# A change to a kernel

A Trainium2 kernel in Tile. Each change is traced through the code before it is run; then its result is given, and at the end why.

## The inputs

From the reference program:

~~~python
kernel_name = 'mk_seq_preln_d1_jaxref_r4_29c9e0'
_drawn_inputs = setup_inputs
def setup_inputs(seed: int=0):
    np.random.seed(seed)
    _w = jnp.asarray
    def _L0_attn_setup():
        import jax, jax.numpy as jnp
        import numpy as np
        NUM_HEADS = 16
        def _l2_normalize_complex(z):
            n = jnp.sqrt(jnp.sum(jnp.abs(z) ** 2, axis=-1, keepdims=True))
            return z / n
        key = jax.random.key(seed)
        k1, k2, k3, k4 = jax.random.split(key, 4)
        B, S, D = (4, 1024, 512)
        scale = 1.0 / np.sqrt(D)
        return {'x': jax.random.normal(k1, (B, S, D), dtype=jnp.float32), 'W_q': jax.random.normal(k2, (D, D), dtype=jnp.float32) * scale, 'W_kv': jax.random.normal(k3, (D, D), dtype=jnp.float32) * scale, 'W_o': jax.random.normal(k4, (D, D), dtype=jnp.float32) * scale}
    _L0_attn_in = _L0_attn_setup()
    def _L0_ffn_setup():
        import jax, jax.numpy as jnp
        import numpy as np
        B, S, H, I = (1, 64, 512, 1536)
        def _quantized_matmul(x, w, scale):
            wq = w.astype(jnp.float8_e4m3fn).astype(x.dtype)
            y = jnp.einsum('bsi,io->bso', x, wq)
            return y * scale
        key = jax.random.key(seed)
        ks = jax.random.split(key, 7)
        return {'x': jax.random.normal(ks[0], (B, S, H), dtype=jnp.float32), 'gate_w': jax.random.normal(ks[1], (H, I), dtype=jnp.float32) * 0.02, 'up_w': jax.random.normal(ks[2], (H, I), dtype=jnp.float32) * 0.02, 'down_w': jax.random.normal(ks[3], (I, H), dtype=jnp.float32) * 0.02, 'gate_scale': jax.random.uniform(ks[4], (I,), dtype=jnp.float32, minval=0.5, maxval=1.5), 'up_scale': jax.random.uniform(ks[5], (I,), dtype=jnp.float32, minval=0.5, maxval=1.5), 'down_scale': jax.random.uniform(ks[6], (H,), dtype=jnp.float32, minval=0.5, maxval=1.5)}
    _L0_ffn_in = _L0_ffn_setup()
    _d = {'L0_attn_x': _L0_attn_in['x'], 'L0_attn_W_q': _L0_attn_in['W_q'], 'L0_attn_W_kv': _L0_attn_in['W_kv'], 'L0_attn_W_o': _L0_attn_in['W_o'], 'L0_ffn_gate_w': _L0_ffn_in['gate_w'], 'L0_ffn_up_w': _L0_ffn_in['up_w'], 'L0_ffn_down_w': _L0_ffn_in['down_w'], 'L0_ffn_gate_scale': _L0_ffn_in['gate_scale'], 'L0_ffn_up_scale': _L0_ffn_in['up_scale'], 'L0_ffn_down_scale': _L0_ffn_in['down_scale']}
    _x0 = _d['L0_attn_x']
    _d['L0_attn_x'] = jax.random.normal(jax.random.fold_in(jax.random.key(seed), 1), (4, 512, 512), dtype=_x0.dtype)
    del _x0
    return _d
def setup_inputs(seed=0):
    import zlib
    import numpy as np
    out = dict(_drawn_inputs(seed))
    spreads = {}
    factors = {}
    for name, (base, spread) in spreads.items():
        noise = np.random.default_rng([zlib.crc32(name.encode()), seed]).standard_normal(out[name].shape)
        drawn = base * np.exp(spread * noise) if base else spread * noise
        out[name] = jnp.asarray(drawn.astype(out[name].dtype))
    for name, factor in factors.items():
        out[name] = (out[name] * factor).astype(out[name].dtype)
    return out
~~~

## The kernel

This version passes the check below.

~~~python
from contextlib import ExitStack
import concourse.bass as bass
import concourse.tile as tile
from concourse import mybir
from concourse._compat import with_exitstack
F32 = mybir.dt.float32
I32 = mybir.dt.int32
F32R = mybir.dt.float32r
AF = mybir.ActivationFunctionType
ALU = mybir.AluOpType
AX = mybir.AxisListType
PSUM = bass.MemoryType.PSUM
P = 128
HD = 32
HK = HD // 2
EPS = 1e-5
E4M3_MIN_NORMAL = 2.0**-6
E4M3_OVERFLOW = 464.0
ROUNDER = 1.5 * 2.0**20
DOWN = 2.0**-40
HUGE = 2.0**127
@with_exitstack
def tile_fft_attention_then_fp8_ffn(
    ctx: ExitStack,
    tc: tile.TileContext,
    x: bass.AP,
    w_q: bass.AP,
    w_kv: bass.AP,
    w_oT: bass.AP,
    gate_w: bass.AP,
    up_w: bass.AP,
    down_w: bass.AP,
    gate_scale: bass.AP,
    up_scale: bass.AP,
    down_scale: bass.AP,
    tables: bass.AP,
    out: bass.AP,
):
    nc = tc.nc
    B, S, D = x.shape
    FF = gate_w.shape[1]
    H = D // HD
    KC = D // P
    MC = FF // P
    TC = S // P
    NB = FF // S
    ctx.enter_context(tc.manual_schedule())
    const = ctx.enter_context(tc.tile_pool(name="const", bufs=1))
    big = ctx.enter_context(tc.tile_pool(name="big", bufs=6))
    work = ctx.enter_context(tc.tile_pool(name="work", bufs=2))
    ps = ctx.enter_context(tc.tile_pool(name="ps", bufs=2, space=PSUM))
    dram = ctx.enter_context(tc.tile_pool(name="dram", bufs=1, space=bass.MemoryType.DRAM))
    chunks = [(b, c) for b in range(B) for c in range(TC)]
    N = len(chunks)
    tab = const.tile([P, 4, P], F32, name="tab")
    nc.sync.dma_start(tab[:, :2, :], tables[:, :2, :])
    fwd, ident, inv, tri = (tab[:, i, :] for i in range(4))
    xt = {}
    def load_x(i):
        b, c = chunks[i]
        t = work.tile([P, D], F32, tag="x", name=f"x_{b}_{c}", bufs=6)
        nc.sync.dma_start(t, x[b, c * P : (c + 1) * P, :])
        xt[i] = t
    def big_tile(name, dtype=F32):
        return big.tile([P, KC, D], dtype, tag="big", name=name)
    raw = []
    for i, w in enumerate((w_q, w_kv, w_oT)):
        t = big_tile(f"raw{i}")
        for j in range(KC):
            nc.sync.dma_start(t[:, j, :], w[j * P : (j + 1) * P, :])
            if (i, j) == (0, 1):
                load_x(0)
        raw.append(t)
        if i == 0:
            load_x(1)
        elif i == 1:
            nc.sync.dma_start(tab[:, 2:, :], tables[:, 2:, :])
            load_x(2)
    gus = const.tile([P, 2, MC], F32, name="gus")
    dsc = const.tile([P, D], F32, name="dsc")
    nc.scalar.dma_start(gus[:, 0, :], gate_scale)
    nc.scalar.dma_start(gus[:, 1, :], up_scale)
    nc.scalar.dma_start(dsc, down_scale.partition_broadcast(P))
    over = const.tile([P, 1], F32, name="over")
    nc.gpsimd.memset(over, -E4M3_OVERFLOW * DOWN * HUGE)
    table = const.tile([P, 1], F32, name="table")
    nc.gpsimd.memset(table, 0.0)
    nc.scalar.activation(table, table, AF.Silu)
    nhalf = const.tile([P, H], F32, name="nhalf")
    nc.gpsimd.memset(nhalf, -0.5)
    tri_r = const.tile([P, P], F32R, name="tri_r")
    wg = const.tile([P, KC, FF], F32R, name="wg")
    wu = const.tile([P, KC, FF], F32R, name="wu")
    wd = const.tile([P, MC, D], F32R, name="wd")
    y_all = dram.tile([B, TC, P, D], F32, name="y_all")
    wq = big_tile("wq")
    wkv = big_tile("wkv")
    wo = big_tile("wo")
    def fold_in(w, r):
        pw = [ps.tile([P, D], F32, tag="acc", name=f"pw{i}", bufs=4) for i in range(KC)]
        for j in range(KC):
            for i in range(KC):
                nc.tensor.matmul(
                    pw[i][:, j * P : (j + 1) * P],
                    lhsT=r[:, j, i * P : (i + 1) * P],
                    rhs=fwd,
                    start=True,
                    stop=True,
                )
        for i in range(KC):
            (nc.scalar.copy, nc.vector.tensor_copy)[i % 2](w[:, i, :], pw[i])
    def fold_out(w, r):
        for j in range(KC):
            pw = ps.tile([P, D], F32, tag="acc", name="pw", bufs=4)
            nc.tensor.matmul(pw, lhsT=inv, rhs=r[:, j, :], start=True, stop=True)
            nc.scalar.copy(w[:, j, :], pw)
    U1 = 12
    QN = 1024
    QH = QN // D
    units = []
    for n in range(NB):
        for dst, src in ((wg, gate_w), (wu, up_w), (wd, down_w)):
            for k in range(0, KC, QH):
                if src is down_w:
                    to = dst[:, n * KC + k : n * KC + k + QH, :]
                else:
                    to = dst[:, k : k + QH, n * D : (n + 1) * D]
                units.append((to, src, n, k))
    staged = {}
    quant = {}
    def load_unit(u):
        _, src, n, k = units[u]
        if k == 0:
            t = big_tile("rawf")
            if src is down_w:
                rows = src[n * KC * P : (n + 1) * KC * P, :]
            else:
                rows = src[:, n * D : (n + 1) * D]
            nc.sync.dma_start(t, rows.rearrange("(k p) n -> p k n", p=P))
            staged[u] = staged[u + 1] = t
    def quant_abs(u):
        if u >= len(units):
            return
        k = units[u][3]
        w = staged[u][:, k : k + QH, :]
        a = work.tile([P, QH, D], F32, tag="qa", name=f"qa_{u}")
        nc.scalar.activation(a, w, AF.Abs, scale=DOWN)
        quant[u] = (w, a)
    def quant_step(u):
        if u not in quant:
            return
        w, a = quant[u]
        m = work.tile([P, QH, D], F32, tag="qm", name=f"qm_{u}", bufs=1)
        nc.vector.tensor_scalar(
            m.bitcast(I32), a.bitcast(I32), 0x7F800000, None, ALU.bitwise_and
        )
        if u < U1:
            nc.scalar.activation(a, a, AF.Identity, scale=HUGE, bias=over)
        else:
            nc.gpsimd.tensor_scalar(a, a, -E4M3_OVERFLOW * DOWN, HUGE, ALU.add, ALU.mult)
        quant[u] = (w, a, m)
    def quant_floor(u):
        if u in quant:
            _, a, m = quant[u]
            nc.vector.scalar_tensor_tensor(m, a, E4M3_MIN_NORMAL * DOWN, m, ALU.max, ALU.max)
    def quant_round(u, part=None):
        if u in quant:
            w, a, m = quant[u]
            if part != 1:
                nc.vector.scalar_tensor_tensor(a, m, ROUNDER / DOWN, w, ALU.mult, ALU.add)
            if part != 0:
                nc.vector.scalar_tensor_tensor(
                    units[u][0], m, -ROUNDER / DOWN, a, ALU.mult, ALU.add
                )
    def stats(src, name):
        st = work.tile([P, 6], F32, tag="st6", name=f"st_{name}", bufs=3)
        nc.vector.bn_stats(st, src)
        mv = work.tile([P, 2], F32, tag="mv", name=f"mv_{name}", bufs=5)
        nc.vector.bn_aggr(mv, st)
        rstd = work.tile([P, 1], F32, tag="rstd", name=f"rstd_{name}", bufs=5)
        nc.vector.tensor_scalar(rstd, mv[:, 1:2], EPS, None, ALU.add)
        nc.gpsimd.tensor_tensor(rstd, rstd, nhalf[:, 0:1], ALU.pow)
        return mv, rstd
    def normed(src, mv_rstd, name):
        mv, rstd = mv_rstd
        xn = work.tile([P, D], F32, tag="xn", name=f"xn_{name}", bufs=3)
        nc.vector.tensor_scalar(xn, src, mv[:, 0:1], rstd, ALU.subtract, ALU.mult)
        return xn
    def transpose(src, name):
        pt = ps.tile([P, KC, P], F32, tag="tp", name=f"pt_{name}")
        for k in range(KC):
            nc.tensor.transpose(pt[:, k, :], src[:, k * P : (k + 1) * P], ident)
        return pt
    def heads(t):
        return t.rearrange("p (h f) -> p h f", f=HD)
    st_x, xns, xnTs, pqs, sss, rns, qns, kns, carries, cums, qvs, qvTs, pos = (
        {} for _ in range(13)
    )
    def nm(i):
        return "%d_%d" % chunks[i]
    def x_stats(i):
        st_x[i] = stats(xt[i], f"a{nm(i)}")
    def x_norm(i):
        xns[i] = normed(xt[i], st_x.pop(i), f"a{nm(i)}")
    def x_transpose(i):
        pt = transpose(xns.pop(i), f"a{nm(i)}")
        xnTs[i] = work.tile([P, KC, P], F32, tag="T", name=f"xnT_{nm(i)}", bufs=3)
        nc.scalar.copy(xnTs[i], pt)
    def spectrum(i, j):
        if j == 1:
            pqs[i] = {}
        pq = ps.tile([P, D], F32, tag="acc", name=f"pq{j}_{nm(i)}", bufs=4)
        w = (wq, wkv)[j]
        for k in range(KC):
            nc.tensor.matmul(
                pq, lhsT=xnTs[i][:, k, :], rhs=w[:, k, :], start=k == 0, stop=k == KC - 1
            )
        pqs[i][j] = pq
    def squares(i, j):
        sq = work.tile([P, D], F32, tag="tmp", name=f"sq{j}_{nm(i)}")
        nc.scalar.activation(sq, pqs[i][j], AF.Square)
        ss = work.tile([P, H], F32, tag=f"ss{j}", name=f"ss{j}_{nm(i)}")
        nc.vector.tensor_reduce(ss, heads(sq), AX.X, ALU.add)
        sss[i, j] = ss
    def norms(i, j):
        rns[i, j] = work.tile([P, H], F32, tag=f"rn{j}", name=f"rn{j}_{nm(i)}")
        nc.gpsimd.tensor_tensor(rns[i, j], sss.pop((i, j)), nhalf, ALU.pow)
    def scaled(i, j, t):
        nc.vector.tensor_tensor(
            heads(t),
            heads(pqs[i][j]),
            rns[i, j].unsqueeze(2).to_broadcast([P, H, HD]),
            ALU.mult,
        )
    def k_scaled(i):
        kn = work.tile([P, D], F32, tag="kn", name=f"kn_{nm(i)}")
        scaled(i, 1, kn)
        if i in carries:
            row = carries.pop(i)
            nc.vector.tensor_tensor(kn[:1, :], kn[:1, :], row, ALU.add)
        kh = work.tile([P, D], F32R, tag="kh", name=f"kh_{nm(i)}", bufs=3)
        kl = work.tile([P, D], F32R, tag="kl", name=f"kl_{nm(i)}", bufs=3)
        nc.scalar.copy(kh, kn)
        kns[i] = (kn, kh, kl)
    def k_low(i):
        kn, kh, kl = kns[i]
        nc.vector.tensor_tensor(kl, kn, kh.bitcast(F32), ALU.subtract)
    def q_scaled(i):
        qns[i] = work.tile([P, D], F32, tag="qn", name=f"qn_{nm(i)}")
        scaled(i, 0, qns[i])
    def running(i):
        cum = ps.tile([P, D], F32, tag="b", name=f"cum_{nm(i)}")
        for n, v in enumerate(kns[i][1:]):
            nc.tensor.matmul(cum, lhsT=tri_r, rhs=v, start=n == 0, stop=n == 1)
        cums[i] = cum
    def carry(i):
        if chunks[i][1] + 1 < TC:
            end = work.tile([P, D], F32, tag="end", name=f"end_{nm(i)}")
            nc.scalar.copy(end[P - 32 :, :], cums[i][P - 32 :, :])
            row = work.tile([1, D], F32, tag="row", name=f"row_{nm(i)}")
            nc.scalar.dma_start(row, end[P - 1 :, :])
            carries[i + 1] = row
    def products(i):
        qn, cum = qns.pop(i), cums.pop(i)
        qv = work.tile([P, D], F32, tag="qv", name=f"qv_{nm(i)}")
        cross = work.tile([P, D], F32, tag="cross", name=f"cross_{nm(i)}", bufs=1)
        qh, ch, xh = heads(qn), heads(cum), heads(cross)
        nc.vector.tensor_tensor(qv, qn, cum, ALU.mult)
        nc.vector.tensor_tensor(xh[:, :, :HK], qh[:, :, :HK], ch[:, :, HK:], ALU.mult)
        nc.vector.tensor_tensor(xh[:, :, HK:], qh[:, :, HK:], ch[:, :, :HK], ALU.mult)
        qvs[i] = (qv, cross)
    def combined(i):
        qv, cross = qvs[i]
        vh, xh = heads(qv), heads(cross)
        nc.gpsimd.tensor_tensor(
            vh[:, :, 1:HK], vh[:, :, 1:HK], vh[:, :, HK + 1 :], ALU.subtract
        )
        nc.gpsimd.tensor_tensor(
            vh[:, :, HK + 1 :], xh[:, :, 1:HK], xh[:, :, HK + 1 :], ALU.add
        )
    def v_transpose(i):
        pt = transpose(qvs.pop(i)[0], f"v{nm(i)}")
        qvTs[i] = work.tile([P, KC, P], F32, tag="T", name=f"qvT_{nm(i)}", bufs=3)
        nc.scalar.copy(qvTs[i], pt)
    def project(i):
        po = ps.tile([P, D], F32, tag="b", name=f"po_{nm(i)}")
        qvT = qvTs.pop(i)
        for k in range(KC):
            nc.tensor.matmul(
                po, lhsT=qvT[:, k, :], rhs=wo[:, k, :], start=k == 0, stop=k == KC - 1
            )
        pos[i] = po
    def finish(i):
        b, c = chunks[i]
        y = xt.pop(i)
        nc.vector.tensor_tensor(y, pos.pop(i), y, ALU.add)
        nc.sync.dma_start(y_all[b, c], y)
    ys, yhs, yls, st_y = {}, {}, {}, {}
    def load_y(b):
        ys[b] = big_tile(f"ys_{b}")
        nc.sync.dma_start(ys[b], y_all[b].rearrange("c p d -> p c d"))
    def y_stats(b, c):
        st_y[b, c] = stats(ys[b][:, c, :], f"f{b}_{c}")
    def y_norm(b, c):
        if c == 0:
            yhs[b] = big_tile(f"yh_{b}", F32R)
            yls[b] = big_tile(f"yl_{b}", F32R)
        xns["y", b, c] = normed(ys[b][:, c, :], st_y.pop((b, c)), f"f{b}_{c}")
    def y_transpose(b, c):
        pt = transpose(xns.pop(("y", b, c)), f"f{b}_{c}")
        s = slice(c * P, (c + 1) * P)
        hi, lo = yhs[b][:, :, s], yls[b][:, :, s]
        nc.scalar.copy(hi, pt)
        nc.vector.tensor_tensor(lo, pt, hi.bitcast(F32), ALU.subtract)
    def ffn(b, on_pe, between, behind):
        yh, yl = yhs.pop(b), yls.pop(b)
        y = ys.pop(b)
        fused = {}
        pd = []
        for m in range(MC + 1):
            if m < MC:
                pgu = []
                for j, w in enumerate((wg, wu)):
                    p = ps.tile([P, S], F32, tag="b", name=f"gu{j}_{b}_{m}")
                    for k in range(KC):
                        for v in (yh, yl):
                            nc.tensor.matmul(
                                p,
                                lhsT=w[:, k, m * P : (m + 1) * P],
                                rhs=v[:, k, :],
                                start=k == 0 and v is yh,
                                stop=k == KC - 1 and v is yl,
                            )
                    pgu.append(p)
                    if j == 0:
                        on_pe(m, 0)
                g = work.tile([P, S], F32, tag="tmp", name=f"g_{b}_{m}")
                nc.scalar.activation(g, pgu[0], AF.Silu, scale=gus[:, 0, m : m + 1])
                f = work.tile([P, S], F32, tag="qn", name=f"f_{b}_{m}")
                nc.vector.scalar_tensor_tensor(
                    f, pgu[1], gus[:, 1, m : m + 1], g, ALU.mult, ALU.mult
                )
                fh = work.tile([P, S], F32R, tag="kh", name=f"fh_{b}_{m}", bufs=3)
                fl = work.tile([P, S], F32R, tag="kl", name=f"fl_{b}_{m}", bufs=3)
                nc.scalar.copy(fh, f)
                between(m)
                nc.vector.tensor_tensor(fl, f, fh.bitcast(F32), ALU.subtract)
                fused[m] = (fh, fl)
                on_pe(m, 1)
            last = b == B - 1
            if last and m == MC - 2:
                ready = []
            elif last and m == MC - 1:
                ready = [m - 2]
            elif last and m == MC:
                ready = [m - 2, m - 1]
            else:
                ready = [m - 1] if m > 0 else []
            for c in range(TC if ready else 0):
                if m == 1:
                    pd.append(ps.tile([P, D], F32, tag="acc", name=f"pd_{b}_{c}", bufs=4))
                for n in ready:
                    for v in fused[n]:
                        nc.tensor.matmul(
                            pd[c],
                            lhsT=v[:, c * P : (c + 1) * P],
                            rhs=wd[:, n, :],
                            start=n == 0 and v is fused[n][0],
                            stop=n == MC - 1 and v is fused[n][1],
                        )
            if m < MC:
                behind(m)
        for c in range(TC):
            o = work.tile([P, D], F32, tag="x", name=f"o_{b}_{c}", bufs=6)
            nc.vector.tensor_tensor(o, pd[c], dsc, ALU.mult)
            add = nc.vector if b == B - 1 and c % 2 else nc.gpsimd
            add.tensor_tensor(o, o, y[:, c, :], ALU.add)
            nc.sync.dma_start(out[b, c * P : (c + 1) * P, :], o)
    def pair(n):
        return range(2 * n, 2 * n + 2) if 0 <= n < TC // 2 else ()
    def at(f, i, *more):
        if 0 <= i < N:
            f(i, *more)
    x_stats(0)
    x_norm(0)
    fold_in(wq, raw[0])
    x_transpose(0)
    x_stats(1)
    x_norm(1)
    x_stats(2)
    fold_in(wkv, raw[1])
    nc.vector.tensor_copy(tri_r, tri)
    turn = [0] + list(range(2, U1 + 1))
    for i in range(N):
        u = turn.index(i) if i in turn else None
        at(spectrum, i, 1)
        if i == 0:
            load_unit(0)
            fold_out(wo, raw[2])
            squares(0, 1)
            quant_abs(0)
        if i == N - 6:
            load_y(0)
        at(finish, i - 3)
        at(load_x, i + 3)
        at(k_scaled, i - 1)
        if u:
            quant_step(u)
        at(k_low, i - 1)
        if i == 1:
            quant_floor(0)
            quant_round(0)
        at(x_norm, i + 2)
        if i > 0:
            squares(i, 1)
        at(norms, i, 1)
        at(x_transpose, i + 1)
        if i != 2:
            at(v_transpose, i - 2)
        for c in pair(i - (N - 4)):
            y_stats(0, c)
        at(q_scaled, i - 1)
        at(spectrum, i, 0)
        if i == 2:
            v_transpose(0)
        if u:
            quant_floor(u)
        squares(i, 0)
        for c in pair(i - (N - 2)):
            y_transpose(0, c)
        at(running, i - 1)
        at(carry, i - 1)
        for c in pair(i - (N - 3)):
            y_norm(0, c)
        at(products, i - 1)
        at(combined, i - 1)
        if u == 0:
            quant_step(0)
        norms(i, 0)
        at(x_stats, i + 3)
        if u:
            quant_round(u)
        if i + 1 in turn:
            u = turn.index(i + 1)
            load_unit(u)
            quant_abs(u)
        at(project, i - 2)
    for u in range(U1, len(units)):
        load_unit(u)
    finish(N - 3)
    k_scaled(N - 1)
    k_low(N - 1)
    q_scaled(N - 1)
    parts = []
    for u in range(U1, len(units)):
        parts += [(quant_step, u), (quant_floor, u), (quant_round, u, 0), (quant_round, u, 1)]
    def next_part():
        if parts:
            f, *of = parts.pop(0)
            if f is quant_step:
                quant_abs(of[0])
            f(*of)
    for b in range(B):
        def on_pe(m, part, b=b):
            if part == 0:
                if b == 0 and m < 2:
                    v_transpose(N - 2 + m)
                if b == 0 and m == 1:
                    finish(N - 2)
                return
            if b == 0 and m == 0:
                running(N - 1)
                products(N - 1)
                combined(N - 1)
                project(N - 2)
            if b + 1 < B and m >= MC - 2:
                for c in pair(m - (MC - 2)):
                    y_transpose(b + 1, c)
        def between(m, b=b):
            if b == 0 and m > 0:
                next_part()
        def behind(m, b=b):
            if b == 0:
                if m == 1:
                    project(N - 1)
                    finish(N - 1)
                for _ in range(2 if m > 0 else 1):
                    next_part()
            if b + 1 < B:
                if m == 4:
                    load_y(b + 1)
                for c in pair(m - (MC - 3)):
                    y_norm(b + 1, c)
                for c in pair(m - (MC - 4)):
                    y_stats(b + 1, c)
        ffn(b, on_pe, between, behind)
def _tables():
    import numpy as np
    n = np.arange(HD)[:, None]
    k = np.arange(1, HK)[None, :]
    a = 2.0 * np.pi * ((n * k) % HD) / HD
    one, alt = np.ones((HD, 1)), 1.0 - 2.0 * (n % 2)
    rt = 1.0 / np.sqrt(HD)
    fwd = np.concatenate([one * rt, np.cos(a) / 4, alt * rt, np.sin(a) / 4], axis=1)
    inv = np.concatenate([one, np.cos(a), alt, np.sin(a)], axis=1) / HD
    t = np.zeros((P, 4, P), np.float32)
    t[:, 0] = np.kron(np.eye(P // HD), fwd)
    t[:, 1] = np.eye(P)
    t[:, 2] = np.kron(np.eye(P // HD), inv)
    t[:, 3] = np.triu(np.ones((P, P)))
    return t
def kernel(**inputs):
    import numpy as np
    import concourse.bacc as bacc
    from concourse.bass_utils import run_bass_kernel_spmd
    def chunked(v):
        return np.ascontiguousarray(np.asarray(v).reshape(-1, P).T)
    given = {k: np.asarray(v) for k, v in inputs.items()}
    sent = {
        "x": given["L0_attn_x"],
        "w_q": given["L0_attn_W_q"],
        "w_kv": given["L0_attn_W_kv"],
        "w_oT": given["L0_attn_W_o"].T,
        "gate_w": given["L0_ffn_gate_w"],
        "up_w": given["L0_ffn_up_w"],
        "down_w": given["L0_ffn_down_w"],
        "gate_scale": chunked(given["L0_ffn_gate_scale"]),
        "up_scale": chunked(given["L0_ffn_up_scale"]),
        "down_scale": given["L0_ffn_down_scale"],
        "tables": _tables(),
    }
    nc = bacc.Bacc("TRN2", target_bir_lowering=False, num_devices=1)
    arrays, args = {}, []
    for name, a in sent.items():
        a = np.ascontiguousarray(a)
        arrays[f"in_{name}"] = a
        args.append(
            nc.dram_tensor(f"in_{name}", a.shape, mybir.dt.from_np(a.dtype), kind="ExternalInput").ap()
        )
    args.append(nc.dram_tensor("out_0", given["L0_attn_x"].shape, F32, kind="ExternalOutput").ap())
    with tile.TileContext(nc) as tc:
        tile_fft_attention_then_fp8_ffn(tc, *args)
    r = run_bass_kernel_spmd(nc, [arrays], core_ids=[0])
    return r.results[0]["out_0"]
~~~

## The check

Each version is built for the chip and then run in the instruction-level simulator with its race detector on. The run must end, and the outputs must be finite and agree with the reference within bounds. A version can fail by a data race, a semaphore race, a deadlock, NaN or inf, wrong values, a read of memory that it has not written, or a refusal by the build. The simulator fills memory that was never written with NaN and refuses most reads of bytes that still belong to an earlier tile. Tile gives a tile its slot at its first write; tiles of one tag take their slots in the order in which the code first writes them, while other ready work may be reordered; a deadlock over slots is found when the kernel is built.

## Change 1, to the kernel above

~~~diff
--- before.py
+++ after.py
@@ -24,6 +24,7 @@
     ctx: ExitStack,
     tc: tile.TileContext,
     x: bass.AP,
+    xT: bass.AP,
     w_q: bass.AP,
     w_kv: bass.AP,
     w_oT: bass.AP,
@@ -55,7 +56,10 @@
     tab = const.tile([P, 4, P], F32, name="tab")
     nc.sync.dma_start(tab[:, :2, :], tables[:, :2, :])
     fwd, ident, inv, tri = (tab[:, i, :] for i in range(4))
-    xt = {}
+    xt, xTs = {}, {}
+    def load_xT(i):
+        xTs[i] = work.tile([P, KC, P], F32, tag="xT", name=f"xT_{i}", bufs=4)
+        nc.sync.dma_start(xTs[i], xT[i])
     def load_x(i):
         b, c = chunks[i]
         t = work.tile([P, D], F32, tag="x", name=f"x_{b}_{c}", bufs=6)
@@ -64,18 +68,18 @@
     def big_tile(name, dtype=F32):
         return big.tile([P, KC, D], dtype, tag="big", name=name)
     raw = []
-    for i, w in enumerate((w_q, w_kv, w_oT)):
+    for i, w in enumerate((w_kv, w_q, w_oT)):
         t = big_tile(f"raw{i}")
         for j in range(KC):
             nc.sync.dma_start(t[:, j, :], w[j * P : (j + 1) * P, :])
-            if (i, j) == (0, 1):
-                load_x(0)
+            if (i, j) == (0, 0):
+                nc.sync.dma_start(tab, tables)
         raw.append(t)
-        if i == 0:
-            load_x(1)
-        elif i == 1:
-            nc.sync.dma_start(tab[:, 2:, :], tables[:, 2:, :])
-            load_x(2)
+        if i < 2:
+            load_xT(i)
+            load_x(i)
+    load_xT(2)
+    load_x(2)
     gus = const.tile([P, 2, MC], F32, name="gus")
     dsc = const.tile([P, D], F32, name="dsc")
     nc.scalar.dma_start(gus[:, 0, :], gate_scale)
@@ -93,9 +97,16 @@
     wu = const.tile([P, KC, FF], F32R, name="wu")
     wd = const.tile([P, MC, D], F32R, name="wd")
     y_all = dram.tile([B, TC, P, D], F32, name="y_all")
+    wkv = big_tile("wkv")
     wq = big_tile("wq")
-    wkv = big_tile("wkv")
     wo = big_tile("wo")
+    def centered(r, j):
+        t = r[:, j, :]
+        st = work.tile([P, 6], F32, tag="st6", name=f"st_w{j}", bufs=3)
+        nc.vector.bn_stats(st, t)
+        mv = work.tile([P, 2], F32, tag="mv", name=f"mv_w{j}", bufs=5)
+        nc.vector.bn_aggr(mv, st)
+        nc.vector.tensor_scalar(t, t, mv[:, 0:1], None, ALU.subtract)
     def fold_in(w, r):
         pw = [ps.tile([P, D], F32, tag="acc", name=f"pw{i}", bufs=4) for i in range(KC)]
         for j in range(KC):
@@ -193,19 +204,13 @@
         return pt
     def heads(t):
         return t.rearrange("p (h f) -> p h f", f=HD)
-    st_x, xns, xnTs, pqs, sss, rns, qns, kns, carries, cums, qvs, qvTs, pos = (
-        {} for _ in range(13)
+    st_x, xns, pqs, sss, rns, qns, kns, carries, cums, qvs, qvTs, pos = (
+        {} for _ in range(12)
     )
     def nm(i):
         return "%d_%d" % chunks[i]
     def x_stats(i):
         st_x[i] = stats(xt[i], f"a{nm(i)}")
-    def x_norm(i):
-        xns[i] = normed(xt[i], st_x.pop(i), f"a{nm(i)}")
-    def x_transpose(i):
-        pt = transpose(xns.pop(i), f"a{nm(i)}")
-        xnTs[i] = work.tile([P, KC, P], F32, tag="T", name=f"xnT_{nm(i)}", bufs=3)
-        nc.scalar.copy(xnTs[i], pt)
     def spectrum(i, j):
         if j == 1:
             pqs[i] = {}
@@ -213,12 +218,12 @@
         w = (wq, wkv)[j]
         for k in range(KC):
             nc.tensor.matmul(
-                pq, lhsT=xnTs[i][:, k, :], rhs=w[:, k, :], start=k == 0, stop=k == KC - 1
+                pq, lhsT=xTs[i][:, k, :], rhs=w[:, k, :], start=k == 0, stop=k == KC - 1
             )
         pqs[i][j] = pq
     def squares(i, j):
         sq = work.tile([P, D], F32, tag="tmp", name=f"sq{j}_{nm(i)}")
-        nc.scalar.activation(sq, pqs[i][j], AF.Square)
+        nc.scalar.activation(sq, pqs[i][j], AF.Square, scale=st_x[i][1])
         ss = work.tile([P, H], F32, tag=f"ss{j}", name=f"ss{j}_{nm(i)}")
         nc.vector.tensor_reduce(ss, heads(sq), AX.X, ALU.add)
         sss[i, j] = ss
@@ -226,10 +231,12 @@
         rns[i, j] = work.tile([P, H], F32, tag=f"rn{j}", name=f"rn{j}_{nm(i)}")
         nc.gpsimd.tensor_tensor(rns[i, j], sss.pop((i, j)), nhalf, ALU.pow)
     def scaled(i, j, t):
-        nc.vector.tensor_tensor(
+        nc.vector.scalar_tensor_tensor(
             heads(t),
             heads(pqs[i][j]),
+            st_x[i][1],
             rns[i, j].unsqueeze(2).to_broadcast([P, H, HD]),
+            ALU.mult,
             ALU.mult,
         )
     def k_scaled(i):
@@ -280,7 +287,7 @@
         )
     def v_transpose(i):
         pt = transpose(qvs.pop(i)[0], f"v{nm(i)}")
-        qvTs[i] = work.tile([P, KC, P], F32, tag="T", name=f"qvT_{nm(i)}", bufs=3)
+        qvTs[i] = work.tile([P, KC, P], F32, tag="qvT", name=f"qvT_{nm(i)}")
         nc.scalar.copy(qvTs[i], pt)
     def project(i):
         po = ps.tile([P, D], F32, tag="b", name=f"po_{nm(i)}")
@@ -381,14 +388,14 @@
     def at(f, i, *more):
         if 0 <= i < N:
             f(i, *more)
+    for j in range(KC):
+        centered(raw[0], j)
+    fold_in(wkv, raw[0])
     x_stats(0)
-    x_norm(0)
-    fold_in(wq, raw[0])
-    x_transpose(0)
+    for j in range(KC):
+        centered(raw[1], j)
     x_stats(1)
-    x_norm(1)
     x_stats(2)
-    fold_in(wkv, raw[1])
     nc.vector.tensor_copy(tri_r, tri)
     turn = [0] + list(range(2, U1 + 1))
     for i in range(N):
@@ -396,12 +403,13 @@
         at(spectrum, i, 1)
         if i == 0:
             load_unit(0)
-            fold_out(wo, raw[2])
             squares(0, 1)
+            fold_in(wq, raw[1])
             quant_abs(0)
         if i == N - 6:
             load_y(0)
         at(finish, i - 3)
+        at(load_xT, i + 3)
         at(load_x, i + 3)
         at(k_scaled, i - 1)
         if u:
@@ -410,17 +418,17 @@
         if i == 1:
             quant_floor(0)
             quant_round(0)
-        at(x_norm, i + 2)
         if i > 0:
             squares(i, 1)
         at(norms, i, 1)
-        at(x_transpose, i + 1)
         if i != 2:
             at(v_transpose, i - 2)
         for c in pair(i - (N - 4)):
             y_stats(0, c)
         at(q_scaled, i - 1)
         at(spectrum, i, 0)
+        if i == 0:
+            fold_out(wo, raw[2])
         if i == 2:
             v_transpose(0)
         if u:
@@ -513,11 +521,14 @@
     import numpy as np
     import concourse.bacc as bacc
     from concourse.bass_utils import run_bass_kernel_spmd
+    def turned(v):
+        return np.asarray(v).reshape(-1, P, v.shape[-1] // P, P).transpose(0, 3, 2, 1)
     def chunked(v):
         return np.ascontiguousarray(np.asarray(v).reshape(-1, P).T)
     given = {k: np.asarray(v) for k, v in inputs.items()}
     sent = {
         "x": given["L0_attn_x"],
+        "xT": turned(given["L0_attn_x"]),
         "w_q": given["L0_attn_W_q"],
         "w_kv": given["L0_attn_W_kv"],
         "w_oT": given["L0_attn_W_o"].T,
~~~

### Trace

1. The hunks, in diff order.
- Signature: new `xT` between `x` and `w_q`.
- Loads: new tag "xT" ([P,4,128] F32, `bufs=4`) and `load_xT`. Weight order becomes `(w_kv, w_q, w_oT)`. A whole `dma_start(tab, tables)` replaces the half load of `tab[:, 2:, :]`; the half load of `tab[:, :2, :]` stays.
- `wkv = big_tile(...)` moves ahead of `wq`. New `centered` uses tags "st6" and "mv" and writes raw weights in place.
- `x_norm`, `x_transpose` and `xnTs` go; `st_x` is never popped for x. `spectrum` reads `xTs`.
- `squares` gets `scale=st_x[i][1]`. `scaled` becomes `scalar_tensor_tensor` with rstd as its scalar.
- `v_transpose` moves from tag "T" (3 slots) to "qvT" (2 slots).
- Prologue: center and fold wkv, then stats, then center wq.
- Loop: `fold_in(wq, raw[1])` sits in i == 0 after `spectrum(0,1)`; `fold_out` moves behind `spectrum(0,0)`; `load_xT(i+3)` is added.
- Host: `turned` and `sent["xT"]`.

2. Is the host layout right? `reshape(-1, 128, 4, 128).transpose(0,3,2,1)` gives [16, d within block, block, token]. `xT[i]` is [128,4,128] with d on partitions, and chunk i = 4b+c matches `chunks`. `lhsT=xTs[i][:, k, :]` is K=d by M=token, as the old `xnTs` was. The dict order x, xT, w_q equals the signature. The layout holds.

3. Does centering act along the right axis? In `fold_in`, `lhsT=r[:, j, i*P:(i+1)*P]` contracts weight rows with `fwd`, and weight columns become the partitions of `w[:, i, :]`, which `spectrum` contracts with x. Columns are therefore the model dimension. The free-axis mean per row from `bn_stats` is the mean over that dimension, so (x − mean)·W equals x·(W − row mean). Width 512 is the width `stats` already uses. `raw[0]` is now w_kv and goes to `fold_in(wkv, raw[0])`; `raw[1]` goes to wq, centered earlier. The algebra closes.

4. Is rstd applied consistently? `squares` computes (rstd·pq)², and `scaled` computes pq·rstd·rn, with pq in PSUM, rn in SBUF and rstd a [P,1] pointer scalar. That leaves one PSUM tensor input, and the Trainium skill forbids only two of them on VectorE. The ACTIVATE takes a per-partition scale. The carried row is added after scaling, as before. Values agree.

5. Space per partition, in bytes.
- const: 2048+96+2048+32+32+64+512+3·24576 = 78560.
- big: 6·8192 = 49152.
- work, large: x 12288, xT 8192, qa 8192, qm 4096, xn 6144, tmp 4096, kn 4096, kh 6144, kl 6144, qn 4096, end 4096, row 4096, qv 4096, cross 2048, qvT 4096 = 81920.
- work, small (32-byte padding): st6 96, mv 160, rstd 160, ss 256, rn 256 = 928.
- Sum: 210560 against about 208 KiB (about 212,800). It fits by about 2,200.

6. Tag "big", 6 slots. First writes run raw0, raw1, raw2, wkv, rawf (`load_unit(0)`), wq, then wo. wo is seventh and takes raw0, whose last reader is `fold_in(wkv)`. The rawf load for unit 2 takes raw1, free after `fold_in(wq)`. Clean.

7. Tag "xT", 4 slots. Trip 0 writes xT3 as the fourth tile. Trip 1 writes xT4 over xT0, last read by `spectrum(0,0)` in trip 0. In a middle trip, xT(i+3) displaces xT(i−1), read in trip i−1. Last load is i=12. Tag "qvT": `project(i-2)` consumes each tile in the same trip, so two slots suffice.

8. Tag "acc", 4 slots: does the moved `fold_in(wq, raw[1])` find room? PSUM offers no spare: acc 4 + tp 2 + b 2 = 8 banks, each tile 2 KiB.
- Prologue `fold_in(wkv)` uses four and its four copies release them.
- Trip 0: `spectrum(0,1)` writes pq1_0 into one slot. Its readers are `squares(0,1)`, issued next, and `scaled(0,1,kn)` inside `k_scaled(0)`, which is `at(k_scaled, i - 1)` at i=1. pq1_0 thus stays live through trip 0.
- `fold_in(wq)` loops `for j ... for i`: at j=0 it first-writes pw0, pw1, pw2, then pw3. Slots are held by pq1_0, pw0, pw1, pw2; pw3 is the fifth live tile.
- pw0 is freed only by its copy, after the j=1..3 matmuls into it, which stand behind pw3's j=0 matmul on TensorE. pq1_0 is freed only by `k_scaled(0)` in trip 1.
In code order nothing ahead of pw3's first write frees a bank: a cycle over slots.

9. Could reordering open that cycle? pw0's j=1..3 matmuls are ready once weights are centered, so a scheduler free to move them past pw3 would finish pw0, copy it and proceed. The kernel enters `tc.manual_schedule()`, whose body is not printed. Its name and the hand interleaving (`if i != 2` for `v_transpose`, `on_pe`, `between`, `behind`) point to written order being kept per engine. Old code put `fold_out` here, which holds one pw at a time beside pq1_0 and fits in order.

10. Tag "rstd", 5 slots, now held until `q_scaled(i)` in trip i+1. Middle trip i: x(i+3) displaces x(i−2), last read in trip i−1; fine. Trip 12 (N=16): tiles written so far are x0..x14. `y_stats(0,0)` displaces x10, done in trip 11. `y_stats(0,1)` needs a sixth: live are x11, x12, x13, x14 and y0. x11's last reader is `q_scaled(11)`, which follows `y_stats` in the same trip on VectorE. In code order the rstd write waits for a later instruction of its own queue: a second cycle, again openable only by reordering.

11. Remaining places. "mv" tiles are read only by the rstd add for x and by `normed` for y, so five suffice. The doubled `tab` load writes the same values, and Tile tracks the overlapping writes. `centered` updates a raw tile in place before `fold_in` reads it, an ordinary dependency. No unwritten read appears.

12. Weighing. Layout, algebra, operands and space hold. Two slot demands exceed their pools in written order: acc in trip 0 with five banks wanted of four, and rstd in trip 12 with six wanted of five. The acc one is met first, and the build would report it as a deadlock. The remaining uncertainty is whether ready matmuls may overtake pw3 under the manual schedule; if so, the version would likely pass. Forecast: deadlock.

Verdict before the run: it deadlocks (chance of passing: 14 in 100).

### Result

The version deadlocked.

~~~text
DeadlockException: Deadlock detected!
Tile pw3_221 (needed by I-225, InstMatmult from kernel.py::114) is waiting for a slot of tag 'acc' of pool 'ps' (bufs=4); all of that tag's slots are held by pq1_0_0_207, pw0_218, pw1_219, pw2_220.
Tile xT_4_288 (needed by I-289, InstDMACopy from kernel.py::62) is waiting for a slot of tag 'xT' of pool 'work' (bufs=4); all of that tag's slots are held by xT_0_79, xT_1_88, xT_2_97, xT_3_244.
If the tiles on a line above must be live at the same time, raise bufs= for their tag or give some of them another tag.
  line 552, in kernel: with tile.TileContext(nc) as tc:
~~~

## Trying a fix

Step 8 found it: pw3_221 waits behind pq1_0_0_207 and pw0_218 to pw2_220; xT_4_288 is a consequence, since `spectrum(0, 0)` follows on TensorE. `fold_in` must hold one bank at a time. Step 10's rstd shortage peaks at eight in trip 13, so it gets eight slots.

~~~diff
--- before.py
+++ after.py
@@ -109,9 +109,9 @@
         nc.vector.tensor_scalar(t, t, mv[:, 0:1], None, ALU.subtract)
     def fold_in(w, r):
-        pw = [ps.tile([P, D], F32, tag="acc", name=f"pw{i}", bufs=4) for i in range(KC)]
-        for j in range(KC):
-            for i in range(KC):
+        for i in range(KC):
+            pw = ps.tile([P, D], F32, tag="acc", name=f"pw{i}", bufs=4)
+            for j in range(KC):
                 nc.tensor.matmul(
-                    pw[i][:, j * P : (j + 1) * P],
+                    pw[:, j * P : (j + 1) * P],
                     lhsT=r[:, j, i * P : (i + 1) * P],
                     rhs=fwd,
@@ -119,6 +119,5 @@
                     stop=True,
                 )
-        for i in range(KC):
-            (nc.scalar.copy, nc.vector.tensor_copy)[i % 2](w[:, i, :], pw[i])
+            (nc.scalar.copy, nc.vector.tensor_copy)[i % 2](w[:, i, :], pw)
     def fold_out(w, r):
         for j in range(KC):
@@ -189,5 +188,5 @@
         mv = work.tile([P, 2], F32, tag="mv", name=f"mv_{name}", bufs=5)
         nc.vector.bn_aggr(mv, st)
-        rstd = work.tile([P, 1], F32, tag="rstd", name=f"rstd_{name}", bufs=5)
+        rstd = work.tile([P, 1], F32, tag="rstd", name=f"rstd_{name}", bufs=8)
         nc.vector.tensor_scalar(rstd, mv[:, 1:2], EPS, None, ALU.add)
         nc.gpsimd.tensor_tensor(rstd, rstd, nhalf[:, 0:1], ALU.pow)
~~~

With `i` outermost, each `pw` receives its four column blocks and is copied out before its bank is needed again; three slots beside pq1_0 suffice. At the rstd peak, x12 to x15 and y0 to y3 fill eight slots. The three extra slots add 96 bytes, giving 210656 of about 212,800. The matmuls and values are unchanged. A fault hidden behind the deadlock, in space or in another tag, is the remaining risk; the recount shows none. Chance of passing: 85 in 100.

The patched version passed the check.

The passing run confirms that the acc cycle is gone; the patched version was not run on a chip. The patch cures the fault and keeps `fold_in(wq, raw[1])` behind `spectrum(0, 1)`. "must hold one bank at a time" is too strong: three `pw` banks fit beside pq1_0_0. Given up is work on all four `pw` tiles as each weight chunk arrives, for wkv too. The `bufs=8` hunk, never tested alone, is not proven necessary.

## Why change 1 failed

The rule is that a tile's first write waits while every slot of its tag is held; the message states it, tag by tag. A slot whose release depends on instructions written after the waiting one, on the same engine, cannot come free in that order. Before change 1 both `fold_in` calls ran ahead of any `spectrum`, so their four `pw` tiles had all of "acc".

On a chip. The build stops while the instructions are being ordered, so no program exists and nothing reaches a chip.

The trace in hindsight. The forecast was right, by the real cause: step 8 decided it. Step 9 left open whether ready matmuls could overtake `pw3`, a guess about `manual_schedule()`, whose body is not printed; the result settles it for these matmuls.

Step 7's counts for "xT" recount correctly; that line of the message follows from the stuck queue.

Step 10's rstd shortage recounts true in written order: six wanted of five in trip 12. No message shows it, since no run had the acc cycle cured and `bufs=5` kept. In the patched version `bufs=8` holds x12 to x15 and y0 to y3 in trip 13, exactly eight.

Step 1 is wrong in "then stats, then center wq": only `x_stats(0)` stands before that centering, and `x_stats(1)` and `x_stats(2)` come after it; nothing turns on this.

Step 11 is false in "read only by the rstd add for x and by `normed` for y": `centered` also reads its "mv" in the subtract, and y's rstd add reads too. Five still suffice.

To carry over. When a block of code is moved, take each first write in it, in any SBUF or PSUM pool, and count the new tile together with the earlier tiles of its tag whose last use can come only in or after that write; the count must not exceed the tag's `bufs`.
